# Sorted-token DRAM scratch: seven per-unit buffers become two shared buffers, blanked at start and reused under new semaphore waits

A Trainium2 kernel in raw Bass, reviewed for correctness before it was run.

## The reference

~~~python
import numpy as np
import jax
import jax.numpy as jnp
def _softmax(x, axis=-1):
    return jax.nn.softmax(x, axis=axis)
def _gelu(x):
    return jax.nn.gelu(x, approximate=True)
def _silu(x):
    return jax.nn.silu(x)
def _sigmoid(x):
    return jax.nn.sigmoid(x)
def _layernorm(x, axis=-1, eps=1e-05):
    m = jnp.mean(x, axis=axis, keepdims=True)
    v = jnp.var(x, axis=axis, keepdims=True)
    return (x - m) / jnp.sqrt(v + eps)
def _scatter_add(tgt, idx, src, axis=0):
    return tgt.at[idx].add(src)
def _segment_sum(src, seg, n):
    return jax.ops.segment_sum(src, seg, n)
kernel_name = 'mk_macaron_d1_jaxref_r8_c54fbb'
def setup_inputs(seed: int=0):
    np.random.seed(seed)
    _w = jnp.asarray
    def _L0_attn_setup():
        import jax, jax.numpy as jnp
        import numpy as np
        key = jax.random.key(seed)
        ks = jax.random.split(key, 5)
        B, T, D = (4, 512, 128)
        x = jax.random.normal(ks[0], (B, T, D), dtype=jnp.float32)
        Wqkv = jax.random.normal(ks[1], (D, 3 * D), dtype=jnp.float32) * D ** (-0.5)
        bqkv = jax.random.normal(ks[2], (3 * D,), dtype=jnp.float32) * 0.02
        Wout = jax.random.normal(ks[3], (D, D), dtype=jnp.float32) * D ** (-0.5)
        bout = jax.random.normal(ks[4], (D,), dtype=jnp.float32) * 0.02
        return {'x': x, 'Wqkv': Wqkv, 'bqkv': bqkv, 'Wout': Wout, 'bout': bout}
    _L0_attn_in = _L0_attn_setup()
    def _L0_ffn_setup():
        import jax, jax.numpy as jnp
        import numpy as np
        N_EMBD = 128
        NUM_EXPERTS = 8
        TOP_K = 2
        D_FF = 4 * N_EMBD
        B, S = (4, 256)
        key = jax.random.key(seed)
        ks = jax.random.split(key, 7)
        scale = lambda fan_in: 1.0 / np.sqrt(fan_in)
        x = jax.random.normal(ks[0], (B, S, N_EMBD), dtype=jnp.float32)
        W_router = jax.random.normal(ks[1], (N_EMBD, NUM_EXPERTS), dtype=jnp.float32) * scale(N_EMBD)
        b_router = jnp.zeros((NUM_EXPERTS,), dtype=jnp.float32)
        W1 = jax.random.normal(ks[2], (NUM_EXPERTS, N_EMBD, D_FF), dtype=jnp.float32) * scale(N_EMBD)
        b1 = jnp.zeros((NUM_EXPERTS, D_FF), dtype=jnp.float32)
        W2 = jax.random.normal(ks[3], (NUM_EXPERTS, D_FF, N_EMBD), dtype=jnp.float32) * scale(D_FF)
        b2 = jnpp = jnp.zeros((NUM_EXPERTS, N_EMBD), dtype=jnp.float32)
        return {'x': x, 'W_router': W_router, 'b_router': b_router, 'W1': W1, 'b1': b1, 'W2': W2, 'b2': b2}
    _L0_ffn_in = _L0_ffn_setup()
    _d = {'L0_attn_x': _L0_attn_in['x'], 'L0_attn_Wqkv': _L0_attn_in['Wqkv'], 'L0_attn_bqkv': _L0_attn_in['bqkv'], 'L0_attn_Wout': _L0_attn_in['Wout'], 'L0_attn_bout': _L0_attn_in['bout'], 'L0_ffn_W_router': _L0_ffn_in['W_router'], 'L0_ffn_b_router': _L0_ffn_in['b_router'], 'L0_ffn_W1': _L0_ffn_in['W1'], 'L0_ffn_b1': _L0_ffn_in['b1'], 'L0_ffn_W2': _L0_ffn_in['W2'], 'L0_ffn_b2': _L0_ffn_in['b2']}
    _x0 = _d['L0_attn_x']
    _d['L0_attn_x'] = jax.random.normal(jax.random.fold_in(jax.random.key(seed), 1), (4, 512, 128), dtype=_x0.dtype)
    del _x0
    return _d
def reference(L0_attn_x, L0_attn_Wqkv, L0_attn_bqkv, L0_attn_Wout, L0_attn_bout, L0_ffn_W_router, L0_ffn_b_router, L0_ffn_W1, L0_ffn_b1, L0_ffn_W2, L0_ffn_b2):
    def _L0_attn_ref(x, Wqkv, bqkv, Wout, bout):
        import jax, jax.numpy as jnp
        import numpy as np
        qkv = jnp.einsum('btd,de->bte', x, Wqkv) + bqkv
        q, k, v = jnp.split(qkv, 3, axis=-1)
        q = q / jnp.linalg.norm(q, axis=-1, keepdims=True)
        k = k / jnp.linalg.norm(k, axis=-1, keepdims=True)
        kv = jnp.sum(k * v, axis=-2, keepdims=True)
        out = q * kv
        return jnp.einsum('btd,de->bte', out, Wout) + bout
    def _L0_ffn_ref(x, W_router, b_router, W1, b1, W2, b2):
        import jax, jax.numpy as jnp
        import numpy as np
        N_EMBD = 128
        NUM_EXPERTS = 8
        TOP_K = 2
        D_FF = 4 * N_EMBD
        B, S = (4, 256)
        Bv, Sv, D = x.shape
        flat_x = x.reshape(-1, D)
        T = flat_x.shape[0]
        logits = flat_x @ W_router + b_router
        top_vals, top_idx = jax.lax.top_k(logits, TOP_K)
        neg_inf = jnp.full_like(logits, -jnp.inf)
        sparse_logits = neg_inf.at[jnp.arange(T)[:, None], top_idx].set(top_vals)
        router_weights = jax.nn.softmax(sparse_logits, axis=-1)
        final_output = jnp.zeros_like(flat_x)
        for e in range(NUM_EXPERTS):
            expert_mask = jnp.any(top_idx == e, axis=-1)
            h = jax.nn.relu(flat_x @ W1[e] + b1[e])
            y = h @ W2[e] + b2[e]
            w = router_weights[:, e] * expert_mask.astype(x.dtype)
            final_output = final_output + y * w[:, None]
        return final_output.reshape(Bv, Sv, D)
    x = L0_attn_x
    x = x + 0.5 * _L0_ffn_ref(_layernorm(x, axis=-1), L0_ffn_W_router, L0_ffn_b_router, L0_ffn_W1, L0_ffn_b1, L0_ffn_W2, L0_ffn_b2)
    x = x + _L0_attn_ref(_layernorm(x, axis=-1), L0_attn_Wqkv, L0_attn_bqkv, L0_attn_Wout, L0_attn_bout)
    x = x + 0.5 * _L0_ffn_ref(_layernorm(x, axis=-1), L0_ffn_W_router, L0_ffn_b_router, L0_ffn_W1, L0_ffn_b1, L0_ffn_W2, L0_ffn_b2)
    return x
_drawn_inputs = setup_inputs
def setup_inputs(seed=0):
    import zlib
    import numpy as np
    out = dict(_drawn_inputs(seed))
    spreads = {'L0_ffn_b_router': (0.0, 0.1), 'L0_ffn_b1': (0.0, 0.1), 'L0_ffn_b2': (0.0, 0.1)}
    factors = {'L0_attn_bqkv': 2.812}
    for name, (base, spread) in spreads.items():
        noise = np.random.default_rng([zlib.crc32(name.encode()), seed]).standard_normal(out[name].shape)
        drawn = base * np.exp(spread * noise) if base else spread * noise
        out[name] = jnp.asarray(drawn.astype(out[name].dtype))
    for name, factor in factors.items():
        out[name] = (out[name] * factor).astype(out[name].dtype)
    return out
~~~

## The kernel before

This version produced NaN or inf:

~~~text
NonfiniteError: x_rows0 has 67072 nan elements, 40.9375%
~~~

Parts that the change does not touch are left out, as marked.

~~~python
from contextlib import ExitStack
import concourse.bass as bass
from concourse import mybir
P = 128
F32 = mybir.dt.float32
F16 = mybir.dt.float16
I32 = mybir.dt.int32
ALU = mybir.AluOpType
ACT = mybir.ActivationFunctionType
AX_X = mybir.AxisListType.X
EPS = 1e-5
W1_SCALE = 16.0
W2_SCALE = 64.0
FAR = -3.0e38
OFFSET = 0.5
UNITS = [(0, (0,)), (0, (1, 2)), (0, (3,)), (1, (0,)), (1, (1,)), (1, (2,)), (1, (3,))]
def macaron(nc, x, w_qkv, b_qkv, w_out, b_out, w_router, b_router, w1, b1, w2, b2, out):
    BATCH, SEQ, D = x.shape
    E, _, FF = w1.shape
    CH = FF // P
    TB = SEQ // P
    NT = BATCH * TB
    LAYERS = 2
    GROUP = TB * D
    AHEAD = 2
    assert D == P
    U = len(UNITS)
    tiles = [E + (2 * SEQ * len(bs) - E) // P for _, bs in UNITS]
    first = [sum(tiles[:u]) for u in range(U + 1)]
    MAXT = max(tiles)
    KMAX = max(len(bs) for _, bs in UNITS) * TB
    unit_of = {(l, b): u for u, (l, bs) in enumerate(UNITS) for b in bs}
    units_in = [sum(l == k for l, _ in UNITS) for k in range(LAYERS)]
    ROUTE_LEN, PICK_LEN, ATT_LEN = 11, 7, 27
    route0 = {0: 0, 1: 11, 2: 15, 3: 26}
    pick = {0: 11, 1: 26, 2: 37}
    weight_at = {e: 14 + 2 * e for e in range(E)}
    begin = {0: 34}
    for u in range(1, U):
        begin[u] = begin[u - 1] + 2 * tiles[u - 1]
    GAP = 18
    att = {}
    for l, bs in UNITS[:units_in[0]]:
        u = unit_of[(0, bs[0])]
        done = begin[u] + 2 * tiles[u] + 4
        for n, b in enumerate(bs):
            att[b] = max(done + GAP + 14 * n, att[b - 1] + 14 if b else 0)
    route1 = {b: att[b] + ATT_LEN for b in range(BATCH)}
    for u in range(units_in[0], U):
        pick[u] = route1[UNITS[u][1][-1]] + ROUTE_LEN
        ready = pick[u] + PICK_LEN
        if ready + 1 > begin[u]:
            late = ready + 1 - begin[u]
            for k in range(u, U):
                begin[k] += late + late % 2
    spread = max(pick[u] for u in range(U)) + 8
    final = {}
    for u in range(units_in[0], U):
        for n, b in enumerate(UNITS[u][1]):
            final[b] = max(begin[u] + 2 * tiles[u] + 4 + GAP + 8 * n, spread + 2, final[b - 1] + 5 if b else 0)
    share0 = pick[units_in[0] - 1] + PICK_LEN
    share1 = spread
    TICKS = max(final.values()) + 8
    up_at = {begin[u] + 2 * j: (u, j) for u in range(U) for j in range(tiles[u])}
    down_at = {begin[u] + 2 * j + 2 * AHEAD + 1: (u, j) for u in range(U) for j in range(tiles[u])}
    def due(n, starts, k):
        return [i for i, t in starts.items() if n - t == k]
    x_v = x.rearrange("b (p j) d -> b p j d", j=TB)
    out_v = out.rearrange("b (p j) d -> b p j d", j=TB)
    x_rows = [nc.dram_tensor(f"x_rows{u}", (tiles[u] * P, 2 * D), F16, kind="Internal").ap() for u in range(U)]
    y_rows = [nc.dram_tensor(f"y_rows{u}", (tiles[u] * P, D), F32, kind="Internal").ap() for u in range(U)]
    with ExitStack() as ctx:
        def sb(name, shape, dt=F32):
            return ctx.enter_context(nc.sbuf_tensor(name, shape, dt))
        def sem(name):
            return ctx.enter_context(nc.semaphore(name))
        bank = [ctx.enter_context(nc.psum_tensor(f"bank{i}", [P, 512], F32)) for i in range(8)]
        up_ps = bank[0:3]
        down_ps = bank[3]
        ps_a, ps_b, ps_c, ps_d = bank[4:8]
        res = sb("res", [P, NT, D])
        ident = sb("ident", [P, P])
        centre = sb("centre", [P, P])
        lift = sb("lift", [1, P])
        before16 = sb("before16", [P, P], F16)
        ones16 = sb("ones16", [P, P], F16)
        ones = sb("ones", [P, 1])
        ones_e = sb("ones_e", [P, E, E])
        before_e = sb("before_e", [P, E, E])
        prio = sb("prio", [P, E])
        iota_tile = sb("iota_tile", [P, MAXT])
        steps = sb("steps", [P, KMAX])
        pick2 = sb("pick2", [P, P], F16)
        w1_raw = sb("w1_raw", [P, E, FF])
        w2_raw = sb("w2_raw", [P, E, CH, D])
        w1_s = sb("w1_s", [P, E, 2, FF], F16)
        w2_s = sb("w2_s", [P, E, CH, 2, D], F16)
        wr = sb("wr", [P, E])
        wr_c = sb("wr_c", [P, E])
        wqkv = sb("wqkv", [P, 3 * D])
        wqkv_c = sb("wqkv_c", [P, 3 * D])
        wout = sb("wout", [P, D])
        br_row = sb("br_row", [1, E])
        bqkv_row = sb("bqkv_row", [1, 3 * D])
        b_o = sb("b_o", [P, D])
        b2_raw = sb("b2_raw", [64, E * D])
        b2_s = sb("b2_s", [P, E, D], F16)
        R4 = LAYERS * BATCH * TB
        stats = sb("stats", [P, R4, 6])
        mv = sb("mv", [P, R4, 2])
        sq = sb("sq", [P, R4])
        root = sb("root", [P, R4])
        rstd = sb("rstd", [P, R4])
        level = sb("level", [P, R4])
        shift = sb("shift", [P, R4])
        xn = sb("xn", [P, 2, TB, D])
        x_s = sb("x_s", [P, NT, 2, D], F16)
        xnT = sb("xnT", [P, 2, GROUP])
        lg = sb("lg", [P, NT, E])
# ... lines 120 to 127 left out
        oh = sb("oh", [P, 2, NT, E])
        mask16 = sb("mask16", [P, NT, E], F16)
        til = sb("til", [P, E])
        start_t = sb("start_t", [P, E])
        base = sb("base", [P, NT, E])
        slot_f = sb("slot_f", [P, 2, NT])
        eid_f = sb("eid_f", [P, MAXT])
        slot_i = sb("slot_i", [P, LAYERS, 2, NT], I32)
        eid = sb("eid", [P, U, MAXT], I32)
        dlt = sb("dlt", [P, LAYERS, NT])
        ex = sb("ex", [P, LAYERS, NT])
        den = sb("den", [P, NT])
        wgt = sb("wgt", [P, LAYERS, 2, NT])
        xT = [sb(f"xT{i}", [P, 2, MAXT * P], F16) for i in range(3)]
        h_s = sb("h_s", [P, 3, 2, FF], F16)
        y_sb = [sb(f"y_sb{i}", [P, MAXT, D]) for i in range(2)]
        pairs = sb("pairs", [P, E * FF])
        assert E * FF >= 8 * GROUP
        b1_row = pairs[0:1, 0:E * FF]
        part, kxv, v_sb, res_b = (pairs[:, 2 * k * GROUP:2 * (k + 1) * GROUP].rearrange("p (b t d) -> p b t d", b=2, t=TB)
                                  for k in range(4))
        k_sq = sb("k_sq", [P, 2, D])
        wout_b = sb("wout_b", [P, 2, D])
        kv_sum = sb("kv_sum", [P, BATCH])
        a_mv = sb("a_mv", [P, NT, 2])
        a_stats = sb("a_stats", [P, NT, 6])
        a_sq = sb("a_sq", [P, 3, NT])
        a_root = sb("a_root", [P, 3, NT])
        a_rstd = sb("a_rstd", [P, 3, NT])
        a_level = sb("a_level", [P, NT])
        a_shift = sb("a_shift", [P, NT])
        assert E * FF >= 8 * GROUP and E * CH * D >= 2 * BATCH * GROUP
        w1_room = w1_raw[:, :, :].rearrange("p e f -> p (e f)")
        w2_room = w2_raw[:, :, :, :].rearrange("p e c d -> p (e c d)")
        a_xn = w1_room[:, 0:2 * GROUP].rearrange("p (b t d) -> p b t d", b=2, t=TB)
        a_xT = w1_room[:, 2 * GROUP:4 * GROUP].rearrange("p (b n) -> p b n", b=2)
        q32 = w1_room[:, 4 * GROUP:6 * GROUP].rearrange("p (b n) -> p b n", b=2)
        q_sq = w1_room[:, 6 * GROUP:8 * GROUP].rearrange("p (b n) -> p b n", b=2)
        back = w2_room[:, 0:2 * BATCH * GROUP].rearrange("p (b c t d) -> p b c t d", b=BATCH, c=2, t=TB)
        x_in = [sem(f"x_in{b}") for b in range(BATCH)]
        wr_in = sem("wr_in")
        b1_in = sem("b1_in")
        qkv_in = sem("qkv_in")
        wo_in = sem("wo_in")
        b2_in = sem("b2_in")
        w1_in = [sem(f"w1_in{e}") for e in range(E)]
        w2_in = [sem(f"w2_in{e}") for e in range(E)]
        consts = sem("consts")
        wr_ps = sem("wr_ps")
        wr_ok = sem("wr_ok")
        qkv_ps = sem("qkv_ps")
        qkv_ok = sem("qkv_ok")
        w1_ps = sem("w1_ps")
        w1_hi = sem("w1_hi")
        w1_lo = sem("w1_lo")
        w2_hi = sem("w2_hi")
        w2_lo = sem("w2_lo")
        b2_hi = sem("b2_hi")
        b2_ok = sem("b2_ok")
        r_var = sem("r_var")
        r_dev = sem("r_dev")
        r_s = sem("r_s")
        r_xn = sem("r_xn")
        r_hi = sem("r_hi")
        r_lo = sem("r_lo")
        r_T = sem("r_T")
        r_xT = sem("r_xT")
        r_lg = sem("r_lg")
        r_lgc = sem("r_lgc")
        r_mask = sem("r_mask")
        r_dlt = sem("r_dlt")
        r_pre = sem("r_pre")
        r_base = sem("r_base")
        r_slot = sem("r_slot")
        r_eid = sem("r_eid")
        r_ex = sem("r_ex")
        s_done = [sem(f"s_done{u}") for u in range(U)]
        CHUNK = 5
        x_ld = [[sem(f"x_ld{i}_{c}") for c in range((MAXT + CHUNK - 1) // CHUNK)] for i in range(3)]
        e_up = sem("e_up")
        e_hi = sem("e_hi")
        e_lo = sem("e_lo")
        e_down = sem("e_down")
        e_y = sem("e_y")
        y_st = [sem(f"y_st{u}") for u in range(U)]
        c_got = [sem(f"c_got{b}") for b in range(BATCH)]
        c_part = sem("c_part")
        c_done = sem("c_done")
        a_var = sem("a_var")
        a_dev = sem("a_dev")
        a_s = sem("a_s")
        a_rb = sem("a_rb")
        a_n = sem("a_n")
        a_T = sem("a_T")
        a_xTc = sem("a_xTc")
        a_kvm = sem("a_kvm")
        a_q = sem("a_q")
        a_v = sem("a_v")
        a_kxv = sem("a_kxv")
        a_kk = sem("a_kk")
        a_rk = sem("a_rk")
        a_qe = sem("a_qe")
        a_p = sem("a_p")
        a_sum = sem("a_sum")
        a_rq = sem("a_rq")
        a_w = sem("a_w")
        a_y = sem("a_y")
        a_res = sem("a_res")
        chain = sem("chain")
        out_st = sem("out_st")
        def order(l, b):
            return l * BATCH + b
        def cols(l, b):
            return slice(order(l, b) * TB, order(l, b) * TB + TB)
        def span(u):
            bs = UNITS[u][1]
            return slice(bs[0] * TB, (bs[-1] + 1) * TB)
        def chunks(u):
            return [(k, min(k + CHUNK, tiles[u])) for k in range(0, tiles[u], CHUNK)]
        def stores(u):
            return (tiles[u] + 1) // 2
        block = ctx.enter_context(nc.Block())
        @block.sync
        def _(sp):
            def row(ap):
                return ap.rearrange("(a n) -> a n", a=1)
            sp.dma_start(res[:, 0:TB, :], x_v[0]).then_inc(x_in[0], 16)
            sp.dma_start(wr[:, :], w_router).then_inc(wr_in, 16)
            sp.dma_start(br_row[:, :], row(b_router)).then_inc(wr_in, 16)
            sp.dma_start(b1_row[:, :], b1.rearrange("(a e) f -> a (e f)", a=1)).then_inc(b1_in, 16)
            for e in range(E):
                sp.dma_start(w1_raw[:, e, :], w1[e]).then_inc(w1_in[e], 16)
                sp.dma_start(w2_raw[:, e, :, :], w2[e].rearrange("(c p) d -> p c d", p=P)).then_inc(w2_in[e], 16)
                if e in (0, 1, 2):
                    b = e + 1
                    sp.dma_start(res[:, b * TB:(b + 1) * TB, :], x_v[b]).then_inc(x_in[b], 16)
                if e == 1:
                    for half in (0, 32):
                        sp.dma_start(b2_raw[half:half + 1, :], b2.rearrange("(a e) d -> a (e d)", a=1)).then_inc(b2_in, 16)
            sp.dma_start(wqkv[:, :], w_qkv).then_inc(qkv_in, 16)
            sp.dma_start(bqkv_row[:, :], row(b_qkv)).then_inc(qkv_in, 16)
            sp.dma_start(wout[:, :], w_out).then_inc(wo_in, 16)
            sp.dma_start(b_o[:, :], row(b_out).to_broadcast((P, D))).then_inc(wo_in, 16)
            def load_sorted(u):
                sp.wait_ge(s_done[u], 16 * 2 * TB * len(UNITS[u][1]))
                if u >= 3:
                    sp.wait_ge(e_up, first[u - 2])
                for c, (k, m) in enumerate(chunks(u)):
                    sp.dma_start_transpose(xT[u % 3][:, :, k * P:m * P], x_rows[u][k * P:m * P, :]).then_inc(x_ld[u % 3][c], 16)
            def store_rows(u, k, m):
                sp.wait_ge(e_y, first[u] + m)
                sp.dma_start(y_rows[u][k * P:m * P, :].rearrange("(j p) d -> p j d", p=P), y_sb[u % 2][:, k:m, :]).then_inc(y_st[u], 16)
            def store_out(b):
                sp.wait_ge(c_done, order(1, b) + 1)
                sp.dma_start(out_v[b], res[:, b * TB:(b + 1) * TB, :]).then_inc(out_st, 16)
            for n in range(TICKS):
                for u in due(n, begin, -2):
                    load_sorted(u)
                if n in down_at:
                    u, j = down_at[n]
                    if j % 2 or j == tiles[u] - 1:
                        store_rows(u, j - j % 2, j + 1)
                for b in due(n, final, 5):
                    store_out(b)
            sp.wait_ge(out_st, 16 * BATCH)
        @block.gpsimd
        def _(pool):
            g = nc.gpsimd
            g.memset(ident[:, :], 0.0).then_inc(consts, 1)
            g.memset(ones16[:, :], 1.0).then_inc(consts, 1)
            g.memset(ones[:, :], 1.0).then_inc(consts, 1)
            g.memset(ones_e[:, :, :], 1.0).then_inc(consts, 1)
            g.memset(lift[:, :], 1.0 / (D * OFFSET)).then_inc(consts, 1)
            g.memset(pick2[:, :], 0.0).then_inc(consts, 1)
            g.memset(b2_s[:, :, :], 0.0).then_inc(consts, 1)
            pool.wait_ge(consts, 7)
            g.affine_select(out=ident[:, :], in_=ident[:, :], compare_op=ALU.not_equal, fill=1.0, base=0,
                            pattern=[[-1, P]], channel_multiplier=1).then_inc(consts, 1)
            pool.wait_ge(consts, 8)
            g.tensor_scalar(centre[:, :], ident[:, :], -1.0 / D, None, ALU.add).then_inc(consts, 1)
            g.affine_select(out=before16[:, :], in_=ones16[:, :], compare_op=ALU.is_gt, fill=0.0, base=0,
                            pattern=[[1, P]], channel_multiplier=-1).then_inc(consts, 1)
            g.affine_select(out=before_e[:, :, :], in_=ones_e[:, :, :], compare_op=ALU.is_gt, fill=0.0, base=0,
                            pattern=[[1, E], [-1, E]], channel_multiplier=0).then_inc(consts, 1)
            g.iota(iota_tile[:, :], [[1, MAXT]], base=0, channel_multiplier=0,
                   allow_small_or_imprecise_dtypes=True).then_inc(consts, 1)
            g.iota(prio[:, :], [[-1, E]], base=E, channel_multiplier=0,
                   allow_small_or_imprecise_dtypes=True).then_inc(consts, 1)
            g.iota(steps[:, :], [[P, KMAX]], base=0, channel_multiplier=0,
                   allow_small_or_imprecise_dtypes=True).then_inc(consts, 1)
            pool.wait_ge(consts, 14)
            g.memset(steps[:, 0:1], -1.0).then_inc(consts, 1)
            pool.wait_ge(consts, 15)
            g.memset(pick2[0:1, :], W1_SCALE * W2_SCALE / 16.0).then_inc(consts, 1)
            pool.wait_ge(consts, 16)
            g.memset(pick2[32:33, :], W1_SCALE * W2_SCALE / 16.0).then_inc(consts, 1)
            def scatter(u):
                l, bs = UNITS[u]
                pool.wait_ge(r_lo, order(l, bs[-1]) + 1)
                pool.wait_ge(r_slot, u + 1)
                for t in range(bs[0] * TB, (bs[-1] + 1) * TB):
                    for c in range(2):
                        g.indirect_dma_start(x_rows[u], bass.IndirectOffsetOnAxis(ap=slot_i[:, l, c, t:t + 1], axis=0),
                                             x_s[:, t, :, :].rearrange("p h d -> p (h d)"), None,
                                             bounds_check=tiles[u] * P - 1, oob_is_err=False).then_inc(s_done[u], 16)
            def gather(u):
                l, bs = UNITS[u]
                pool.wait_ge(y_st[u], 16 * stores(u))
                for b in bs:
                    if l:
                        pool.wait_ge(c_done, order(0, b) + 1)
                    else:
                        pool.wait_ge(w2_lo, E)
                    for t in range(TB):
                        for c in range(2):
                            g.indirect_dma_start(back[:, b, c, t, :], None, y_rows[u],
                                                 bass.IndirectOffsetOnAxis(ap=slot_i[:, l, c, b * TB + t:b * TB + t + 1], axis=0)
                                                 ).then_inc(c_got[b], 16)
            for n in range(TICKS):
                for u in due(n, pick, PICK_LEN):
                    scatter(u)
                for u in range(U):
                    if n == begin[u] + 2 * tiles[u] + 5:
                        gather(u)
        @block.scalar
        def _(act):
            s = nc.scalar
            def weight_up_hi(e):
                act.wait_ge(w1_ps, e + 1)
                s.activation(w1_s[:, e, 0, :], (ps_b, ps_c)[e % 2][:, :], ACT.Copy, scale=W1_SCALE).then_inc(w1_hi, 1)
            def weight_down_hi(e):
                act.wait_ge(w2_in[e], 16)
                s.activation(w2_s[:, e, :, 0, :], w2_raw[:, e, :, :], ACT.Copy, scale=W2_SCALE).then_inc(w2_hi, 1)
            def fold_router():
                act.wait_ge(wr_ps, 1)
                s.activation(wr_c[:, :], ps_d[:, 0:E], ACT.Copy).then_inc(wr_ok, 1)
            def fold_qkv():
                act.wait_ge(qkv_ps, 1)
                s.activation(wqkv_c[:, :], ps_a[:, 0:3 * D], ACT.Copy).then_inc(qkv_ok, 1)
            def split_b2():
                act.wait_ge(b2_in, 32)
                act.wait_ge(consts, 17)
                s.activation(b2_s[0:1, :, :].rearrange("p e d -> p (e d)"), b2_raw[0:1, :], ACT.Copy, scale=16.0).then_inc(b2_hi, 1)
                s.activation(b2_s[32:33, :, :].rearrange("p e d -> p (e d)"), b2_raw[32:33, :], ACT.Copy, scale=16.0).then_inc(b2_hi, 1)
            def route_root(l, b):
                act.wait_ge(r_var, order(l, b) + 1)
                s.activation(root[:, cols(l, b)], sq[:, cols(l, b)], ACT.Sqrt).then_inc(r_dev, 1)
            def route_norm(l, b, t):
                i = order(l, b)
                if t == 0:
                    act.wait_ge(r_s, i + 1)
                    if i >= 2:
                        act.wait_ge(r_T, i - 1)
                        act.wait_ge(r_lo, i - 1)
                for k in (t, t + 1):
                    r = s.activation(xn[:, i % 2, k, :], res[:, b * TB + k, :], ACT.Identity,
                                     scale=rstd[:, i * TB + k:i * TB + k + 1], bias=shift[:, i * TB + k:i * TB + k + 1])
                if t:
                    r.then_inc(r_xn, 1)
            def route_hi(l, b):
                i = order(l, b)
                act.wait_ge(r_xn, i + 1)
                if l:
                    act.wait_ge(s_done[unit_of[(0, b)]], 16 * 2 * TB * len(UNITS[unit_of[(0, b)]][1]))
                s.activation(x_s[:, b * TB:(b + 1) * TB, 0, :], xn[:, i % 2, :, :], ACT.Copy).then_inc(r_hi, 1)
            def route_xT(l, b):
                i = order(l, b)
                act.wait_ge(r_T, i + 1)
                if i >= 2:
                    act.wait_ge(r_lg, i - 1)
                s.activation(xnT[:, i % 2, :], ps_d[:, :], ACT.Copy).then_inc(r_xT, 1)
            def shares(l):
                act.wait_ge(r_dlt, sum(units_in[:l + 1]))
                s.activation(ex[:, l, :], dlt[:, l, :], ACT.Exp).then_inc(r_ex, 1)
            def hidden(u, j):
                q = first[u] + j
                act.wait_ge(e_up, q + 1)
                if q >= 3:
                    act.wait_ge(e_down, q - 2)
                s.activation(h_s[:, q % 3, 0, :], up_ps[q % 3][:, :], ACT.Relu).then_inc(e_hi, 1)
            def expert_out(u, j):
                q = first[u] + j
                act.wait_ge(e_down, q + 1)
                if u >= 2:
                    act.wait_ge(y_st[u - 2], 16 * stores(u - 2))
                s.activation(y_sb[u % 2][:, j, :], down_ps[:, 0:D], ACT.Copy, scale=1.0 / (W1_SCALE * W2_SCALE)).then_inc(e_y, 1)
            def att_root(b):
                act.wait_ge(a_var, b + 1)
                s.activation(a_root[:, 0, b * TB:(b + 1) * TB], a_sq[:, 0, b * TB:(b + 1) * TB], ACT.Sqrt).then_inc(a_dev, 1)
            def att_norm(b, t):
                if t == 0:
                    act.wait_ge(a_s, b + 1)
                    if b >= 2:
                        act.wait_ge(a_T, b - 1)
                    else:
                        act.wait_ge(w1_ps, E)
                for k in (t, t + 1):
                    i = b * TB + k
                    r = s.activation(a_xn[:, b % 2, k, :], res[:, i, :], ACT.Identity,
                                     scale=a_rstd[:, 0, i:i + 1], bias=a_shift[:, i:i + 1])
                if t:
                    r.then_inc(a_n, 1)
            def att_xT(b):
                act.wait_ge(a_T, b + 1)
                if b >= 2:
                    act.wait_ge(a_q, b - 1)
                s.activation(a_xT[:, b % 2, :], ps_a[:, :], ACT.Copy).then_inc(a_xTc, 1)
            def att_v(b, h):
                act.wait_ge(a_kvm, 2 * b + h + 1)
                if b >= 2:
                    act.wait_ge(a_kxv, 2 * (b - 2) + h + 1)
                s.activation(v_sb[:, b % 2, 2 * h:2 * h + 2, :],
                             (ps_b, ps_c)[h][:, :].rearrange("p (t n) -> p t n", t=2)[:, :, D:2 * D], ACT.Copy).then_inc(a_v, 1)
            def att_kk(b, h):
                for t in (2 * h, 2 * h + 1):
                    act.wait_ge(a_kxv, 2 * b + h + 1)
                    r = s.activation(k_sq[:, t % 2, :], (ps_b, ps_c)[h][:, (t % 2) * 2 * D:(t % 2) * 2 * D + D], ACT.Square,
                                     accum_out=a_sq[:, 1, b * TB + t:b * TB + t + 1])
                r.then_inc(a_kk, 1)
            def att_rk(b):
                act.wait_ge(a_kk, 2 * b + 2)
                s.activation(a_root[:, 1, b * TB:(b + 1) * TB], a_sq[:, 1, b * TB:(b + 1) * TB], ACT.Sqrt).then_inc(a_rk, 1)
            def att_q(b):
                act.wait_ge(a_q, b + 1)
                if b >= 2:
                    act.wait_ge(a_y, b - 1)
                s.activation(q32[:, b % 2, :], ps_a[:, :], ACT.Copy).then_inc(a_qe, 1)
            def att_qq(b):
# ... lines 456 to 511 left out
        def _(dve):
# ... lines 513 to 558 left out
            def choose(u, c):
                l, bs = UNITS[u]
                tt = span(u)
                N = len(bs) * TB
                pri = prio[:, :].unsqueeze(1).to_broadcast((P, N, E))
                if c == 0:
                    dve.wait_ge(r_lgc, order(l, bs[-1]) + 1)
                else:
                    link(v.scalar_tensor_tensor(out=lg[:, tt, :], in0=oh[:, 0, tt, :], scalar=FAR, in1=lg[:, tt, :],
                                                op0=ALU.mult, op1=ALU.add))
                link(v.tensor_reduce(top[:, c, tt], lg[:, tt, :], AX_X, ALU.max))
                link(v.tensor_tensor(t0[:, tt, :], lg[:, tt, :], top[:, c, tt].unsqueeze(2).to_broadcast((P, N, E)), ALU.is_equal))
                link(v.tensor_tensor(t1[:, tt, :], t0[:, tt, :], pri, ALU.mult))
                link(v.tensor_reduce(pr[:, tt], t1[:, tt, :], AX_X, ALU.max))
                link(v.tensor_tensor(oh[:, c, tt, :], pri, pr[:, tt].unsqueeze(2).to_broadcast((P, N, E)), ALU.is_equal))
            def choose_end(u):
# ... lines 575 to 580 left out
            def place(u):
                l, bs = UNITS[u]
                tt = span(u)
                N = len(bs) * TB
# ... lines 585 to 593 left out
            def place_slots(u):
                l, bs = UNITS[u]
                tt = span(u)
                N = len(bs) * TB
                dve.wait_ge(r_base, u + 1)
                link(v.tensor_tensor(t5[:, :, tt, :], oh[:, :, tt, :], base[:, tt, :].unsqueeze(1).to_broadcast((P, 2, N, E)), ALU.mult))
                link(v.tensor_reduce(slot_f[:, :, tt], t5[:, :, tt, :], AX_X, ALU.add))
                v.tensor_copy(slot_i[:, l, :, tt], slot_f[:, :, tt]).then_inc(r_slot, 1)
            def place_experts(u):
                n = tiles[u]
                link(v.tensor_tensor(t3[0:1, 0:n, :], iota_tile[0:1, 0:n].unsqueeze(2).to_broadcast((1, n, E - 1)),
                                     start_t[0:1, 1:E].unsqueeze(1).to_broadcast((1, n, E - 1)), ALU.is_ge))
# ... lines 606 to 614 left out
            def residual(u, j):
                q = first[u] + j
                dve.wait_ge(e_hi, q + 1)
                v.scalar_tensor_tensor(out=h_s[:, q % 3, 1, :], in0=up_ps[q % 3][:, :], scalar=0.0, in1=h_s[:, q % 3, 0, :],
                                       op0=ALU.max, op1=ALU.subtract).then_inc(e_lo, 1)
            def combine_first(l, b, h):
                i = order(l, b)
# ... lines 622 to 648 left out
                link(r)
                v.tensor_scalar(a_sq[:, 0, c], a_mv[:, c, 1], EPS, None, ALU.add).then_inc(a_var, 1)
            def att_scale(b):
                c = slice(b * TB, (b + 1) * TB)
                dve.wait_ge(a_dev, b + 1)
                v.scalar_tensor_tensor(out=a_level[:, c], in0=a_root[:, 0, c], scalar=-OFFSET, in1=a_mv[:, c, 0],
                                       op0=ALU.mult, op1=ALU.add)
                link(v.reciprocal(a_rstd[:, 0, c], a_root[:, 0, c]))
                v.scalar_tensor_tensor(out=a_shift[:, c], in0=a_level[:, c], scalar=-1.0, in1=a_rstd[:, 0, c],
                                       op0=ALU.mult, op1=ALU.mult).then_inc(a_s, 1)
            def att_bias(b):
                if b == 0:
                    dve.wait_ge(wo_in, 32)
                v.tensor_tensor(res_b[:, b % 2, :, :], res[:, b * TB:(b + 1) * TB, :],
                                b_o[:, :].unsqueeze(1).to_broadcast((P, TB, D)), ALU.add).then_inc(a_rb, 1)
            def att_kxv(b, h):
                dve.wait_ge(a_v, 2 * b + h + 1)
                if b >= 2:
                    dve.wait_ge(a_sum, b - 1)
                v.tensor_tensor(kxv[:, b % 2, 2 * h:2 * h + 2, :],
                                (ps_b, ps_c)[h][:, :].rearrange("p (t n) -> p t n", t=2)[:, :, 0:D],
                                v_sb[:, b % 2, 2 * h:2 * h + 2, :], ALU.mult).then_inc(a_kxv, 1)
            def att_inverse(b):
                dve.wait_ge(a_rk, b + 1)
                v.reciprocal(a_rstd[:, 1, b * TB:(b + 1) * TB], a_root[:, 1, b * TB:(b + 1) * TB]).then_inc(a_p, 1)
            def att_weight(b):
                dve.wait_ge(a_rq, b + 1)
                if b >= 2:
                    dve.wait_ge(a_y, b - 1)
                link(v.tensor_copy(kv_sum[:, b:b + 1], ps_b[:, 64:65]))
                v.reciprocal(a_rstd[:, 2, b * TB:(b + 1) * TB], a_root[:, 2, b * TB:(b + 1) * TB])
                v.tensor_scalar(wout_b[:, b % 2, :], wout[:, :], kv_sum[:, b:b + 1], None, ALU.mult).then_inc(a_w, 1)
            def att_out(b, h):
                if h == 0:
                    dve.wait_ge(a_y, b + 1)
                    dve.wait_ge(a_rb, b + 1)
                    dve.wait_ge(a_w, b + 1)
                for t in (2 * h, 2 * h + 1):
                    k = b * TB + t
                    r = v.scalar_tensor_tensor(out=res[:, k, :], in0=ps_c[:, t * D:(t + 1) * D], scalar=a_rstd[:, 2, k:k + 1],
                                               in1=res_b[:, b % 2, t, :], op0=ALU.mult, op1=ALU.add)
                if h:
                    r.then_inc(a_res, 1)
                    dve.wait_ge(a_res, b + 1)
            dve.wait_ge(consts, 17)
            for n in range(TICKS):
                for l, starts in ((0, route0), (1, route1)):
                    for b in due(n, starts, 0):
                        route_stats(l, b)
                    for b in due(n, starts, 2):
                        route_var(l, b)
                    for b in due(n, starts, 4):
                        route_scale(l, b)
                    for b in due(n, starts, 8):
                        route_lo(l, b)
                    for b in due(n, starts, 10):
                        route_logits(l, b)
                for u in due(n, pick, 0):
                    choose(u, 0)
                for u in due(n, pick, 1):
                    choose(u, 1)
                for u in due(n, pick, 2):
                    choose_end(u)
                for u in due(n, pick, 4):
                    place(u)
                for u in due(n, pick, 5):
                    place_slots(u)
                for u in due(n, pick, 6):
                    place_experts(u)
                if n == share0 + 1:
                    weights(0)
                if n == share1 + 1:
                    weights(1)
                for e in due(n, weight_at, 1):
                    weight_up_lo(e)
                    weight_down_lo(e)
                    if e == 1:
                        split_b2()
                for l, starts in ((0, att), (1, final)):
                    for k in range(2):
                        for b in due(n, starts, k):
                            combine_first(l, b, k)
                        for b in due(n, starts, k + 2):
                            combine_second(l, b, k)
                for b in due(n, att, 4):
                    att_stats(b)
                for b in due(n, att, 6):
                    att_var(b)
                for b in due(n, att, 9):
# ... lines 738 to 755 left out
        def _(pe):
# ... lines 757 to 775 left out
            def route_turn(l, b):
# ... lines 777 to 779 left out
                if i:
                    pe.wait_ge(r_lgc, i)
                else:
                    pe.wait_ge(wr_ok, 1)
                if u:
# ... lines 785 to 794 left out
            def count_up(u):
                N = len(UNITS[u][1]) * TB
# ... lines 797 to 803 left out
            def load_experts(u):
                pe.wait_ge(r_eid, u + 1)
                out_e = []
                for j in range(0, tiles[u], 8):
                    out_e += nc.values_load_multi_w_load_instructions(
                        eid[0:1, u, j:min(j + 8, tiles[u])], engines=(mybir.EngineType.PE,), min_val=0, max_val=E - 1,
                        skip_runtime_bounds_check_because="an expert is a count of at most E - 1 starts")[1]
                return out_e
            def product_up(u, j, e):
                q = first[u] + j
                pe.wait_ge(w1_lo, min(j, E - 1) + 1)
                for c, (k, m) in enumerate(chunks(u)):
                    if j == k:
                        pe.wait_ge(x_ld[u % 3][c], 16 * (u // 3 + 1))
                if q >= 3:
                    pe.wait_ge(e_lo, q - 2)
                x_hi, x_lo = xT[u % 3][:, 0, j * P:(j + 1) * P], xT[u % 3][:, 1, j * P:(j + 1) * P]
                for c in range(CH):
                    o = up_ps[q % 3][:, c * P:(c + 1) * P]
                    w = [w1_s[:, bass.ds(e, 1), h, c * P:(c + 1) * P].rearrange("p a f -> p (a f)") for h in range(2)]
                    mm(o, w[0], x_hi, start=True, stop=False)
                    mm(o, w[0], x_lo, start=False, stop=False)
                    r = mm(o, w[1], x_hi, start=False, stop=True)
                r.then_inc(e_up, 1)
            def product_down(u, j, e):
# ... lines 829 to 835 left out
                o = down_ps[:, 0:D]
                mm(o, pick2[:, :], b2_s[:, bass.ds(e, 1), :].rearrange("p a d -> p (a d)"), start=True, stop=False)
                for c in range(CH):
                    for h in range(2):
                        w = w2_s[:, bass.ds(e, 1), c, h, :].rearrange("p a d -> p (a d)")
                        mm(o, h_s[:, q % 3, 0, c * P:(c + 1) * P], w, start=False, stop=False)
                pe.wait_ge(e_lo, q + 1)
                for c in range(CH):
                    w = w2_s[:, bass.ds(e, 1), c, 0, :].rearrange("p a d -> p (a d)")
                    r = mm(o, h_s[:, q % 3, 1, c * P:(c + 1) * P], w, start=False, stop=(c == CH - 1))
                r.then_inc(e_down, 1)
            def att_turn(b):
                pe.wait_ge(a_n, b + 1)
                if b:
                    pe.wait_ge(a_qe, 2 * b)
                else:
                    pe.wait_ge(qkv_ok, 1)
                for t in range(TB):
                    r = nc.tensor.transpose(ps_a[:, t * P:(t + 1) * P], a_xn[:, b % 2, t, :], ident[:, :])
                r.then_inc(a_T, 1)
            def att_kv(b, h):
                if h == 0:
                    pe.wait_ge(a_xTc, b + 1)
                    if b:
                        pe.wait_ge(a_res, b)
                    else:
                        pe.wait_ge(w1_lo, E)
                for t in (2 * h, 2 * h + 1):
# ... lines 864 to 915 left out
_INS = ['L0_attn_x', 'L0_attn_Wqkv', 'L0_attn_bqkv', 'L0_attn_Wout', 'L0_attn_bout', 'L0_ffn_W_router',
        'L0_ffn_b_router', 'L0_ffn_W1', 'L0_ffn_b1', 'L0_ffn_W2', 'L0_ffn_b2']
def kernel(**inputs):
# ... lines 919 to 924 left out
    for name in _INS:
        a = _np.ascontiguousarray(inputs[name])
        arrays[f"in_{name}"] = a
        args.append(nc.dram_tensor(f"in_{name}", a.shape, _mybir.dt.from_np(a.dtype), kind="ExternalInput").ap())
    args.append(nc.dram_tensor("out_0", inputs['L0_attn_x'].shape, _mybir.dt.float32, kind="ExternalOutput").ap())
# ... lines 930 to 933 left out
~~~

## The change

The expert tiles are padded to 128 rows, and the padding rows of `x_rows` were never written before the transposing load read them. The change keeps two DRAM buffers ("rooms") instead of seven and fills both with zeros once. The zeros come from a DVE memset of `y_sb[0]`, viewed as fp16 and copied out by SP. Units then alternate between the rooms, and each scatter waits for the blanking or for the transposing loads of the room's previous user. Old rows left in the padding are finite and are never gathered.

~~~diff
--- before.py
+++ after.py
@@ -66,9 +66,11 @@
     def due(n, starts, k):
         return [i for i, t in starts.items() if n - t == k]
     x_v = x.rearrange("b (p j) d -> b p j d", j=TB)
     out_v = out.rearrange("b (p j) d -> b p j d", j=TB)
-    x_rows = [nc.dram_tensor(f"x_rows{u}", (tiles[u] * P, 2 * D), F16, kind="Internal").ap() for u in range(U)]
+    ROOMS = 2
+    room_tiles = [max(tiles[u] for u in range(U) if u % ROOMS == r) for r in range(ROOMS)]
+    x_rows = [nc.dram_tensor(f"x_rows{r}", (room_tiles[r] * P, 2 * D), F16, kind="Internal").ap() for r in range(ROOMS)]
     y_rows = [nc.dram_tensor(f"y_rows{u}", (tiles[u] * P, D), F32, kind="Internal").ap() for u in range(U)]
     with ExitStack() as ctx:
         def sb(name, shape, dt=F32):
             return ctx.enter_context(nc.sbuf_tensor(name, shape, dt))
@@ -172,8 +174,10 @@
         b2_in = sem("b2_in")
         w1_in = [sem(f"w1_in{e}") for e in range(E)]
         w2_in = [sem(f"w2_in{e}") for e in range(E)]
         consts = sem("consts")
+        blank = sem("blank")
+        x_blank = [sem(f"x_blank{r}") for r in range(ROOMS)]
         wr_ps = sem("wr_ps")
         wr_ok = sem("wr_ok")
         qkv_ps = sem("qkv_ps")
         qkv_ok = sem("qkv_ok")
@@ -257,8 +261,13 @@
             sp.dma_start(b1_row[:, :], b1.rearrange("(a e) f -> a (e f)", a=1)).then_inc(b1_in, 16)
             for e in range(E):
                 sp.dma_start(w1_raw[:, e, :], w1[e]).then_inc(w1_in[e], 16)
                 sp.dma_start(w2_raw[:, e, :, :], w2[e].rearrange("(c p) d -> p c d", p=P)).then_inc(w2_in[e], 16)
+                if e < ROOMS:
+                    if e == 0:
+                        sp.wait_ge(blank, 1)
+                    sp.dma_start(x_rows[e].rearrange("(p j) d -> p (j d)", p=P),
+                                 y_sb[0][:, 0:room_tiles[e], :].rearrange("p j d -> p (j d)").bitcast(F16)).then_inc(x_blank[e], 16)
                 if e in (0, 1, 2):
                     b = e + 1
                     sp.dma_start(res[:, b * TB:(b + 1) * TB, :], x_v[b]).then_inc(x_in[b], 16)
                 if e == 1:
@@ -272,9 +281,9 @@
                 sp.wait_ge(s_done[u], 16 * 2 * TB * len(UNITS[u][1]))
                 if u >= 3:
                     sp.wait_ge(e_up, first[u - 2])
                 for c, (k, m) in enumerate(chunks(u)):
-                    sp.dma_start_transpose(xT[u % 3][:, :, k * P:m * P], x_rows[u][k * P:m * P, :]).then_inc(x_ld[u % 3][c], 16)
+                    sp.dma_start_transpose(xT[u % 3][:, :, k * P:m * P], x_rows[u % ROOMS][k * P:m * P, :]).then_inc(x_ld[u % 3][c], 16)
             def store_rows(u, k, m):
                 sp.wait_ge(e_y, first[u] + m)
                 sp.dma_start(y_rows[u][k * P:m * P, :].rearrange("(j p) d -> p j d", p=P), y_sb[u % 2][:, k:m, :]).then_inc(y_st[u], 16)
             def store_out(b):
@@ -324,11 +333,16 @@
             def scatter(u):
                 l, bs = UNITS[u]
                 pool.wait_ge(r_lo, order(l, bs[-1]) + 1)
                 pool.wait_ge(r_slot, u + 1)
+                if u < ROOMS:
+                    pool.wait_ge(x_blank[u], 16)
+                else:
+                    for c in range(len(chunks(u - ROOMS))):
+                        pool.wait_ge(x_ld[(u - ROOMS) % 3][c], 16 * ((u - ROOMS) // 3 + 1))
                 for t in range(bs[0] * TB, (bs[-1] + 1) * TB):
                     for c in range(2):
-                        g.indirect_dma_start(x_rows[u], bass.IndirectOffsetOnAxis(ap=slot_i[:, l, c, t:t + 1], axis=0),
+                        g.indirect_dma_start(x_rows[u % ROOMS], bass.IndirectOffsetOnAxis(ap=slot_i[:, l, c, t:t + 1], axis=0),
                                              x_s[:, t, :, :].rearrange("p h d -> p (h d)"), None,
                                              bounds_check=tiles[u] * P - 1, oob_is_err=False).then_inc(s_done[u], 16)
             def gather(u):
                 l, bs = UNITS[u]
@@ -407,8 +421,11 @@
                 s.activation(h_s[:, q % 3, 0, :], up_ps[q % 3][:, :], ACT.Relu).then_inc(e_hi, 1)
             def expert_out(u, j):
                 q = first[u] + j
                 act.wait_ge(e_down, q + 1)
+                if u == 0:
+                    for r in range(ROOMS):
+                        act.wait_ge(x_blank[r], 16)
                 if u >= 2:
                     act.wait_ge(y_st[u - 2], 16 * stores(u - 2))
                 s.activation(y_sb[u % 2][:, j, :], down_ps[:, 0:D], ACT.Copy, scale=1.0 / (W1_SCALE * W2_SCALE)).then_inc(e_y, 1)
             def att_root(b):
@@ -689,8 +706,9 @@
                                                in1=res_b[:, b % 2, t, :], op0=ALU.mult, op1=ALU.add)
                 if h:
                     r.then_inc(a_res, 1)
                     dve.wait_ge(a_res, b + 1)
+            v.memset(y_sb[0][:, 0:max(room_tiles), :], 0.0).then_inc(blank, 1)
             dve.wait_ge(consts, 17)
             for n in range(TICKS):
                 for l, starts in ((0, route0), (1, route1)):
                     for b in due(n, starts, 0):
~~~

## The check

The check is the build for the chip, then a run in the instruction-level simulator with its race detector on. The run must end, and the outputs must be finite and agree with the reference within bounds. The ways it can end:

A. it passes
B. a data race: two accesses to the same memory (SBUF, PSUM or DRAM) that nothing orders, a PSUM bank conflict among them
C. a semaphore race: a wait that different increments can meet, or an increment or clear that is not ordered with a wait and can change what the wait sees
D. deadlock or hang: instructions wait on each other for ever, whether the build finds the cycle, the simulator stops, or the run times out
E. NaN or inf turns up in an output or on the way
F. wrong values: finite, but they differ from the reference by more than the check allows
G. a read of memory that was never written or still holds another tile's data, or an access out of bounds
H. the build refuses the kernel: no space, an operand or instruction that the hardware rules do not allow, or a check of the builder such as low-precision accumulation
I. the chip stops the program with an error

## The review, before the run

**Sizes.** `tiles` is [15, 23, 15, 15, 15, 15, 15], so `room_tiles` is [15, 23]. Room 0 serves units 0, 2, 4, 6 and room 1 serves units 1, 3, 5. `bounds_check=tiles[u] * P - 1` and the slice `[k * P:m * P, :]` stay inside the room for every unit.

**Coverage of the blanking.** The destination `"(p j) d -> p (j d)"` is [128, 3840] fp16 for room 0 and [128, 5888] for room 1, which is every row. The source is 15·128 or 23·128 fp32 per partition, and the bitcast doubles that to the same counts. The memset covers `0:max(room_tiles)`, which is 23 tiles. Both sides are fp16, so no cast is asked of SP; the Trainium skill's "DMA: Bandwidth & Descriptors" allows casts only from GpSimd. The size-changing `.bitcast(F16)` on a rearranged slice is the one new builder feature.

**Room writers and readers.**
- Blank to scatter: `pool.wait_ge(x_blank[u], 16)` covers units 0 and 1, with one DMA per semaphore.
- Scatter to load: SP waits for `s_done[u]` at its full count. Pool had already waited for the blank, so blank to load is ordered through Pool.
- Load to next scatter: Pool waits on every chunk of unit u-2.
  - Scatter 2: `x_ld[0][0..2]` ≥ 16.
  - Scatter 3: `x_ld[1][0..4]` ≥ 16, since 23 tiles make five chunks.
  - Scatter 4: `x_ld[2][0..2]` ≥ 16.
  - Scatter 5: `x_ld[0][0..2]` ≥ 32.
  - Scatter 6: `x_ld[1][0..2]` ≥ 32.
- Scatter u-2 to scatter u follows, because the loads of u-2 were issued after `s_done[u-2]`.

**Can another increment meet these waits?** The next user of `x_ld[(u-2)%3]` is load u+1. It needs `s_done[u+1]`, and so Pool's scatter u+1, which follows scatter u in program order. Load u+1 therefore cannot add to the count early. `blank` has one increment.

**`y_sb[0]`.** DVE writes it, SP's two DMAs read it, then ACT writes it in `expert_out(0, j)`. SP waits on `blank`. ACT waits for both `x_blank` semaphores before its first write, which also orders it after the memset. Units 2, 4 and 6 follow in ACT order, with the existing `y_st[u - 2]` wait.

**Deadlock, by ticks.** `begin` works out to 34, 64, 110, 140, 178, 208, 238.
- Loads stand on SP at 32, 62, 108, 138, 176, 206, 236.
- Scatters stand on Pool at 18, 33, 44, 131, 177, 191, 207.
- The load each new wait needs is at 32 for scatter 2 (44), 62 for scatter 3 (131), 108 for scatter 4 (177), 138 for scatter 5 (191) and 176 for scatter 6 (207). All are earlier.
- The tightest place is load 4 at 176, which needs scatter 4 at 177, which stands behind `gather(3)` at 175. That gather needs unit 3's last store, at SP tick 173, before load 4. No cycle forms.
- The early `sp.wait_ge(blank, 1)` depends only on DVE's first instruction, placed before `dve.wait_ge(consts, 17)`.

**Stale rows.** Later units see zeros or an earlier unit's normalised rows in their padding. Each row contributes only to its own output row, and `gather` reads only slots from `slot_i`. The values stay finite and cannot leak.

**Other visible protocols.** `xT[u % 3]` reuse is held by `e_up >= first[u - 2]`. `stores(15)` = 8 and `stores(23)` = 12 match the store calls. `h_s` and `up_ps` reuse is held by `e_down` and `e_lo`. ACT's square waits for DVE's read of the same PSUM bank through `a_kxv`, which the skill's "PSUM — Partial Sum Buffer" page calls for.

**Numerics.** The routing is fp32 and the experts use split fp16 with both cross products. Only a near tie in a top-2 could move a row visibly.

**Least trusted place.** The path after the first transposing load is the least certain. The earlier version stopped there: 67072 NaNs at 40.9375% is 262 of the 640 rows in the first chunk. Expert output, attention and the second layer were not shown to run in this form, and some of those lines are left out. The bitcast comes second.

Chances: A 72%, B 7%, C 2%, D 3%, E 2%, F 7%, G 2%, H 4%, I 1%.

Forecast: A

## The result

The version failed with a data race.

~~~text
RaceCondition: Single-core race (core 0)
WRITE(k_sq) without proper synchronization with prior op WRITE(k_sq) which is Activation instruction #128, but this WRITE is only synchronized with Activation instructions through #124.
Prior Instruction I-1015 : ACT Activation wait:S[a_kxv]>=1 out=[dt.float32@k_sq_set:[[256, 128], [1, 128]], dt.float32@a_sq_set+16:[[48, 128], [1, 1]]] in=[dt.float32@bank5_set:[[512, 128], [1, 128]], 0, 1, 0] func=ActivationFunctionType.Square 
Current Instruction I-1022 : ACT Activation wait:S[a_kxv]>=2 out=[dt.float32@k_sq_set:[[256, 128], [1, 128]], dt.float32@a_sq_set+18:[[48, 128], [1, 1]]] in=[dt.float32@bank6_set:[[512, 128], [1, 128]], 0, 1, 0] func=ActivationFunctionType.Square 
~~~

## The repair

A later version passed the same check. Against the failing version:

~~~diff
--- before.py
+++ after.py
@@ -142,19 +142,19 @@
         wgt = sb("wgt", [P, LAYERS, 2, NT])
         xT = [sb(f"xT{i}", [P, 2, MAXT * P], F16) for i in range(3)]
         h_s = sb("h_s", [P, 3, 2, FF], F16)
         y_sb = [sb(f"y_sb{i}", [P, MAXT, D]) for i in range(2)]
         pairs = sb("pairs", [P, E * FF])
         assert E * FF >= 8 * GROUP
         b1_row = pairs[0:1, 0:E * FF]
         part, kxv, v_sb, res_b = (pairs[:, 2 * k * GROUP:2 * (k + 1) * GROUP].rearrange("p (b t d) -> p b t d", b=2, t=TB)
                                   for k in range(4))
-        k_sq = sb("k_sq", [P, 2, D])
+        k_sq = sb("k_sq", [P, 2 * TB, D])
         wout_b = sb("wout_b", [P, 2, D])
         kv_sum = sb("kv_sum", [P, BATCH])
         a_mv = sb("a_mv", [P, NT, 2])
         a_stats = sb("a_stats", [P, NT, 6])
         a_sq = sb("a_sq", [P, 3, NT])
         a_root = sb("a_root", [P, 3, NT])
         a_rstd = sb("a_rstd", [P, 3, NT])
         a_level = sb("a_level", [P, NT])
         a_shift = sb("a_shift", [P, NT])
@@ -450,21 +450,23 @@
                     act.wait_ge(a_q, b - 1)
                 s.activation(a_xT[:, b % 2, :], ps_a[:, :], ACT.Copy).then_inc(a_xTc, 1)
             def att_v(b, h):
                 act.wait_ge(a_kvm, 2 * b + h + 1)
                 if b >= 2:
                     act.wait_ge(a_kxv, 2 * (b - 2) + h + 1)
                 s.activation(v_sb[:, b % 2, 2 * h:2 * h + 2, :],
                              (ps_b, ps_c)[h][:, :].rearrange("p (t n) -> p t n", t=2)[:, :, D:2 * D], ACT.Copy).then_inc(a_v, 1)
             def att_kk(b, h):
+                if b >= 2:
+                    act.wait_ge(a_kk, 2 * b - 2)
                 for t in (2 * h, 2 * h + 1):
                     act.wait_ge(a_kxv, 2 * b + h + 1)
-                    r = s.activation(k_sq[:, t % 2, :], (ps_b, ps_c)[h][:, (t % 2) * 2 * D:(t % 2) * 2 * D + D], ACT.Square,
+                    r = s.activation(k_sq[:, (b % 2) * TB + t, :], (ps_b, ps_c)[h][:, (t % 2) * 2 * D:(t % 2) * 2 * D + D], ACT.Square,
                                      accum_out=a_sq[:, 1, b * TB + t:b * TB + t + 1])
                 r.then_inc(a_kk, 1)
             def att_rk(b):
                 act.wait_ge(a_kk, 2 * b + 2)
                 s.activation(a_root[:, 1, b * TB:(b + 1) * TB], a_sq[:, 1, b * TB:(b + 1) * TB], ACT.Sqrt).then_inc(a_rk, 1)
             def att_q(b):
                 act.wait_ge(a_q, b + 1)
                 if b >= 2:
                     act.wait_ge(a_y, b - 1)
~~~

## Which parts matter

Each of these was run through the same check:

- only the part of the repair at lines 151 to 151 (from `k_sq = sb("k_sq", [P, 2, D])`) of the failing version: failed with a data race, as before
- only the part of the repair at lines 459 to 461 (from `for t in (2 * h, 2 * h + 1):`) of the failing version: was refused by the build ("IndexError: index 2 for dimension 1 is out of range [0, 2) for [128, 2, 128]. Note bass does not support negative indexing. /   line 950, in kernel: macaron(nc, *args) /   line 366, in macaron: @block.scalar")

## Why

**The lines.** The fault is in the attention code, which the change does not touch. `k_sq = sb("k_sq", [P, 2, D])` gives two slots. `att_kk` runs `for t in (2 * h, 2 * h + 1):` and writes `k_sq[:, t % 2, :]`. One batch has TB = 512 / 128 = 4 values of t, over h = 0 and h = 1, so the slots written are 0, 1, 0, 1. The second half writes over the first.

**Which trips the message names.** `a_sq` is [P, 3, NT] with NT = 16, so its row is 48 elements, as printed. The accumulator goes to `a_sq[:, 1, b * TB + t]`, at offset 16 + 4b + t.
- Offset 16 is b = 0, t = 0. It reads `bank5`, which is `ps_b`, after a wait for `a_kxv` >= 1.
- Offset 18 is b = 0, t = 2. It reads `bank6`, which is `ps_c`, after a wait for `a_kxv` >= 2.

Both write slot 0 of `k_sq`.

**Why nothing orders them.** Both run on ACT, but the detector does not accept program order on that engine as ordering for two writes to the same bytes. It wants a wait that reaches back past the earlier write.

The later square's own wait is on `a_kxv`. The second `a_kxv` increment is made by DVE in `att_kxv(0, 1)`, which waited for `a_v` >= 2, that is, for ACT's `att_v(0, 1)`. That chain shows ACT finished only as far as an instruction before the t = 0 square. The message puts it as "through #124", against #128 for the prior write. Which instruction #124 is, is not counted out here.

The first half does end in `r.then_inc(a_kk, 1)`. The only printed wait on `a_kk` is in `att_rk`, for 2b + 2 = 2 at b = 0. That needs both halves, so it must stand after `att_kk(0, 1)` on ACT's queue and cannot help. Any waits in the ACT lines left out did not cover the pair either, by the message.

**Why it appears now.** `att_kk` is the same in the kernel before. That version ended on NaN in `x_rows0`; the blanking let the run reach the attention.

**The repair.** `k_sq` grows to `[P, 2 * TB, D]` and the index becomes `(b % 2) * TB + t`. The four squares of a batch, and those of the next batch, then have eight separate slots, so the reported overlap no longer exists.

A slot returns at batch b + 2. The new `act.wait_ge(a_kk, 2 * b - 2)` covers that reuse: `a_kk` gains two per batch, and 2(b - 2) + 2 = 2b - 2 means that both halves of batch b - 2 are done. This wait applies only for b >= 2, so it plays no part in the reported pair.

**What the part runs decide.** The larger buffer alone failed with a data race as before, since `t % 2` still uses two slots. The second part alone, index and wait together, was refused with "index 2 for dimension 1 is out of range [0, 2)". Size and index are therefore needed together.

The runs do not separate the new wait from the index. `att_rk(b - 2)` already waits on ACT for the same count, 2b - 2. Whether it comes before `att_kk(b, 0)` depends on tick lines left out, so the need for the new wait is not settled (not run).

This truly removes the overlapping writes. In the printed lines, though, nothing reads `k_sq`; the result that is used is the `accum_out`, which has its own column per t. The shared rooms, the blanking and the new scatter waits have nothing to do with this fault, and the repair leaves them alone.

## On a chip

Harm on a chip is unlikely: the clashing bytes are the square's elementwise output, which no printed line reads, and the sums that are used go to separate columns of `a_sq`. This rests on the printed code, with some lines left out; the Trainium skill's "PSUM — Partial Sum Buffer" page calls the ScalarE queue strict FIFO, but nothing shown measures two overlapping ScalarE writes.

## The review in hindsight

The work on the changed area holds up: no complaint arose about the rooms, the `blank` and `x_blank` counts, the `x_ld` waits or the bitcast. The review also named the right region as least trusted, "The path after the first transposing load", and noted that the attention "were not shown to run in this form". It then gave B only 7%.

The step that stopped short is "ACT's square waits for DVE's read of the same PSUM bank through `a_kxv`". It is right as far as it goes, but it checks the square's input and stops there. The same instruction also writes `k_sq`, which appears nowhere in the review. The review names no wait that orders its writes.

The printed code was enough to raise the question. `k_sq` has two slots, the index is `t % 2`, and t runs over 0 to 3, so slot 0 is written at t = 0 and t = 2. Asking which wait on ACT comes between them and covers the first write finds none in the printed lines. `a_kxv` >= 2 goes back to `att_v(0, 1)`, which would cover the first write only if it stood after it on ACT's queue; those tick lines are left out, and the message shows that the first write was not covered. The one printed `a_kk` wait needs both halves. The review checked reuse of `h_s`, `up_ps`, `xT` and `y_sb`; the same question put to `k_sq` would have pointed to the fault.

## What to carry to other kernels

When a change removes an early failure, the code behind it meets the check for the first time, so review that code as closely as the lines changed. For every output of an ACT, DVE or GpSimd instruction, throwaway outputs beside an `accum_out` included, list the slots over all trips and find the wait or explicit drain that orders each second write after the first. The race detector did not accept same-engine program order for two writes to one slot, even in a buffer that no printed line reads. When a ring grows, its size and its index must change together, and the wait that covers a slot's return must be checked again: here the size alone still raced, and the index, with the new wait, was refused without the size.
